# A change to a kernel

A Trainium2 kernel in Tile. Each change is traced through the code before it is run; then its result is given, and at the end why.

## The inputs

From the reference program:

~~~python
kernel_name = 'mk_adaln_d1_jaxref_r4_04c994'
~~~

The reference program's inputs, by name, type and shape:

~~~text
L0_attn_hidden_states: float32 [4, 512, 512]
L0_attn_Wq: float32 [512, 384]
L0_attn_Wk: float32 [512, 384]
L0_attn_Wv: float32 [512, 768]
L0_attn_Wa: float32 [512, 6]
L0_attn_Wb: float32 [512, 6]
L0_attn_Wg: float32 [512, 768]
L0_attn_Wo: float32 [768, 512]
L0_attn_conv_wq: float32 [384, 4]
L0_attn_conv_wk: float32 [384, 4]
L0_attn_conv_wv: float32 [768, 4]
L0_attn_A_log: float32 [6]
L0_attn_dt_bias: float32 [6]
L0_attn_norm_weight: float32 [128]
L0_ffn_w_gate: float32 [2048, 512]
L0_ffn_w_up: float32 [2048, 512]
L0_ffn_w_down: float32 [512, 2048]
L0_c: float32 [4, 512]
L0_wmod: float32 [512, 3072]
~~~

## The kernel

This version passes the check below. Lines that stand in the diff are not repeated here, as marked.

~~~python
from contextlib import ExitStack
import concourse.bass as bass
import concourse.tile as tile
from concourse import mybir
from concourse.masks import make_identity
from concourse._compat import with_exitstack
F32 = mybir.dt.float32
AF = mybir.ActivationFunctionType
ALU = mybir.AluOpType
AX = mybir.AxisListType
PSUM = bass.MemoryType.PSUM
DRAM = bass.MemoryType.DRAM
P = 128
B, T, D = 4, 512, 512
H, DK, DV = 6, 64, 128
FF = 2048
NT = T // P
C = 64
NC = T // C
S = 32
# ... lines 21 to 26 stand in the diff
FAR = -30000.0
NEVER = -3.0e38
@with_exitstack
def adaln_block(
    ctx: ExitStack,
    tc: tile.TileContext,
    x: bass.AP,
    w_q: bass.AP,
    w_k: bass.AP,
    w_v: bass.AP,
    w_ab: bass.AP,
    w_g: bass.AP,
    w_o: bass.AP,
    conv_q: bass.AP,
    conv_k: bass.AP,
    conv_v: bass.AP,
    a_log: bass.AP,
    dt_bias: bass.AP,
    norm_weight: bass.AP,
    w_gate_t: bass.AP,
    w_up_t: bass.AP,
    w_down_t: bass.AP,
    c_t: bass.AP,
    w_mod: bass.AP,
    out: bass.AP,
):
    nc = tc.nc
# ... lines 54 to 60 stand in the diff
    ident = const.tile([P, P], F32, name="ident")
    make_identity(nc, ident)
    eps = const.tile([P, 1], F32, name="eps")
# ... lines 64 to 77 stand in the diff
    pool.memset(blk[C:P, C:P], 1.0)
    upto = wpool.tile([P, P], F32, name="upto")
    pool.affine_select(
        out=upto, in_=blk, pattern=[[1, P]], compare_op=ALU.is_ge, fill=0.0, base=0,
        channel_multiplier=-1,
    )
    start = wpool.tile([P, NC, C + 1], F32, name="start")
    pool.memset(start, NEVER)
    for par in range(2):
        v = start[par * C : (par + 1) * C, par::2, 1:]
        pool.memset(v, 0.0)
        pool.affine_select(
# ... lines 90 to 96 stand in the diff
                t[lo : lo + C, :, 1, :], ident[lo : lo + C, None, lo : lo + C].broadcast_to([C, NT, C])
            )
    kpad = stat.tile([P, 2, NC, C], F32, name="kpad")
    pool.memset(kpad, 0.0)
    qpad = stat.tile([P, 2, NC + 1, C], F32, name="qpad")
    pool.memset(qpad, 0.0)
    for u in range(2):
        us = slice(u * C, (u + 1) * C)
        pool.tensor_copy(qpad[us, u, NC, :], ident[us, us])
    inv_t = [stat.tile([P, NC, 2, C], F32, name=f"inv_t{i}") for i in range(2)]
    for t in inv_t:
        pool.memset(t, 0.0)
    t11 = stat.tile([P, NC, 2, S], F32, name="t11")
    t22 = stat.tile([P, NC, 2, S], F32, name="t22")
    pool.memset(t11, 0.0)
    pool.memset(t22, 0.0)
    xs_ = stat.tile([P, NC, 2, C], F32, name="xs_")
    pool.memset(xs_, 0.0)
    for par in range(2):
        r0 = par * C + S
        pool.tensor_copy(
            xs_[r0 : r0 + S, :, par, S:], ident[r0 : r0 + S, None, r0 : r0 + S].broadcast_to([S, NC, S])
        )
    sc8 = [stat.tile([P, H, NC], F32, name=f"sc8_{i}") for i in range(2)]
    y8 = [stat.tile([P, H, NC], F32, name=f"y8_{i}") for i in range(2)]
    for i in range(2):
        pool.memset(sc8[i], 1.0)
        pool.memset(y8[i], 0.0)
    gd = [dr.tile([H, NC, C + 1], F32, name=f"gd{i}", bufs=1) for i in range(2)]
    yd = [dr.tile([H, NC, C], F32, name=f"yd{i}", bufs=1) for i in range(2)]
    far = stat.tile([H, NC, 1], F32, name="far")
    pool.memset(far, FAR)
    for t in gd:
# ... lines 130 to 136 stand in the diff
            pt = pm[:, : KD * B].rearrange("p (t b) -> p t b", b=B)
            for t in range(KD):
                for k in range(KD):
                    pe.matmul(
                        pt[:, t, :], wm[:, k, t * P : (t + 1) * P], sc_t[:, k, :],
                        start=(k == 0), stop=(k == KD - 1),
                    )
            vec.tensor_scalar_add(mod_t[:, MOD[j]], pt, 1.0 if j in (1, 4) else 0.0)
            return
        for k in range(KD):
            pe.matmul(pm[:B, :], sc_t[:, k, :], wm[:, k, :], start=(k == 0), stop=(k == KD - 1))
        val = w2.tile([P, D], F32, tag="acc", bufs=3, name=f"val{j}")[:B]
        vec.tensor_copy(val, pm[:B, :])
        mag = w2.tile([P, D], F32, tag="tmp", bufs=2, name=f"mag{j}")[:B]
        vec.scalar_tensor_tensor(mag, val, -1.0, val, ALU.mult, ALU.max)
        vec.tensor_scalar(val, val, 0.0, 2.0, ALU.is_ge, ALU.mult)
        vec.tensor_scalar_add(val, val, -1.0)
        vec.scalar_tensor_tensor(mag, mag, 0.25, val, ALU.max, ALU.mult)
        sp.dma_start(gate_d[j // 3], mag)
    modulation(1)
    modulation(0)
    def load(pool_, src, n, name, **kw):
        t = pool_.tile([P, KD, n], F32, name=name, **kw)
        sp.dma_start(t, src.rearrange("(k p) f -> p k f", p=P))
        return t
# ... lines 162 to 174 stand in the diff
        sp.dma_start(cw[nm], src.rearrange("(n p) i -> p n i", p=P))
    neg_a = wpool.tile([P, H], F32, name="neg_a")
    sp.dma_start(neg_a, a_log.partition_broadcast(P))
    act.activation(neg_a, neg_a, AF.Exp)
    pool.tensor_scalar(neg_a, neg_a, -1.0, None, ALU.mult)
    dtb = wpool.tile([P, H], F32, name="dtb")
# ... lines 181 to 219 stand in the diff
                pe.matmul(
                    pv[:, c, :], ht[:, k, c * P : (c + 1) * P], wab[:, k, :],
                    start=(k == 0), stop=(k == KD - 1),
                )
        def small(nm):
            return w2.tile([P, H, NT], F32, tag=nm, bufs=1, name=f"{nm}{b}")
        z, e, t, t2, s, beta = (small(n) for n in ("z", "e", "t", "t2", "s", "beta"))
        gy = w2.tile([P, 2, H, NT], F32, tag="gy", bufs=1, name=f"gy{b}")
        g, y = gy[:, 0], gy[:, 1]
        vec.tensor_tensor(
            z, pv[:, :, 0:H].rearrange("p c h -> p h c"),
            dtb[:, :, None].broadcast_to([P, H, NT]), ALU.add,
        )
        act.activation(beta, pv[:, :, H : 2 * H].rearrange("p c h -> p h c"), AF.Exp, scale=-1.0)
        vec.tensor_scalar_add(beta, beta, 1.0)
        vec.reciprocal(beta, beta)
        vec.scalar_tensor_tensor(e, z, -1.0, z, ALU.mult, ALU.max)
        act.activation(e, e, AF.Exp, scale=-1.0)
        vec.tensor_scalar_add(t, e, 2.0)
        vec.reciprocal(t, t)
        vec.tensor_mul(t, t, e)
        vec.tensor_mul(t2, t, t)
        vec.tensor_scalar_mul(s, t2, 1.0 / 17.0)
        for n in (15.0, 13.0, 11.0, 9.0, 7.0, 5.0, 3.0):
            vec.scalar_tensor_tensor(s, s, 1.0 / n, t2, ALU.add, ALU.mult)
        vec.scalar_tensor_tensor(s, s, 1.0, t, ALU.add, ALU.mult)
        vec.tensor_scalar_max(z, z, 0.0)
        vec.scalar_tensor_tensor(s, s, 2.0, z, ALU.mult, ALU.add)
        vec.tensor_tensor(g, s, neg_a[:, :, None].broadcast_to([P, H, NT]), ALU.mult)
# ... lines 249 to 255 stand in the diff
            for par in range(2):
                r = slice(par * C, (par + 1) * C)
                pool.tensor_scalar(dst[r, :, par::2], src[r], f, None, ALU.mult)
        pgt = ps.tile([P, 512], F32, tag="tr", bufs=1, name=f"pgt{b}")
        pe.transpose(pgt[: 2 * n, :P], gyf, ident)
        gyt = w2.tile([2 * n, P], F32, tag="gyt", bufs=1, name=f"gyt{b}")
        act.copy(gyt, pgt[: 2 * n, :P])
        sp.dma_start(
            gd[b % 2].rearrange("h (c a) i -> (h c) a i", a=2)[:, :, 1:],
            gyt[:n].rearrange("p (a i) -> p a i", a=2),
        )
        sp.dma_start(yd[b % 2].rearrange("h (c a) i -> (h c) (a i)", a=2), gyt[n:])
    def conv_silu(w, col, taps, tcol, ht, nm):
        pp = ps.tile([P, T], F32, tag="mm", name=f"pp_{nm}")
        for k in range(KD):
            pe.matmul(
                pp, w[:, k, col * P : (col + 1) * P], ht[:, k, :], start=(k == 0), stop=(k == KD - 1)
            )
        acc = w2.tile([P, T], F32, tag="acc", bufs=3, name=f"acc_{nm}")
        act.activation(acc, pp, AF.Copy, scale=taps[:, tcol, TAPS - 1 : TAPS])
        for i in range(1, TAPS):
            vec.scalar_tensor_tensor(
                acc[:, i:], pp[:, : T - i], taps[:, tcol, TAPS - 1 - i : TAPS - i], acc[:, i:],
                ALU.mult, ALU.add,
            )
        act.activation(acc, acc, AF.Silu)
        return acc
# ... lines 283 to 289 stand in the diff
        return sq
    ex, at = {}, {}
# ... lines 292 to 302 stand in the diff
                ef, ef, start.rearrange("p c i -> p (c i)"), FAR, ALU.add, ALU.max
            )
            act.activation(ef, ef, AF.Exp)
            pool.tensor_tensor(
                e[:, :, 1:], e[:, :, 1:], sc8[b % 2][:, h, :, None].broadcast_to([P, NC, C]), ALU.mult
            )
            ex[b, h] = e
        yield
        r = unit_norm(kt, 1.0, f"k{n}")
        kf = k_[:, :, 0::2, :]
        vec.tensor_mul(
            kf, kt.rearrange("p (c a i) -> p c a i", a=2, i=C), r.rearrange("p (c a i) -> p c a i", a=2, i=C)
        )
        for u in range(2):
# ... lines 317 to 328 stand in the diff
                    start=True, stop=True,
                )
            vec.tensor_tensor(
                a[:, u * NT : (u + 1) * NT].rearrange("p g a i -> p (g a) i"),
                pa.rearrange("p c (a i) -> p (c a) i", a=2), ex[b, 2 * p + u][:, :, 1:], ALU.mult,
            )
        half = H * NT * 4 // NP
        for r in range(4):
            rows = slice(r * S, (r + 1) * S)
            sp.dma_start(
                ad[b][p * half : (p + 1) * half].rearrange("(g r) j i -> r j g i", r=4)[r],
                a[rows, :, r // 2, (r % 2) * S : (r % 2 + 1) * S],
            )
# ... lines 342 to 350 stand in the diff
        yield
        for j in range(1, S - 1):
            m = S - 1 - j
            v = tmp[:, : m * j].rearrange("p (i c) -> p i c", c=j)
            vec.tensor_tensor(
                v, pm[:, j, j + 1 :, None].broadcast_to([n, m, j]),
                t[:, j : j + 1, :j].broadcast_to([n, m, j]), ALU.mult,
            )
            vec.tensor_add(t[:, j + 1 :, :j], t[:, j + 1 :, :j], v)
            if j % 5 == 0:
                yield
        vec.tensor_copy(pm, t.rearrange("p i c -> p c i"))
        td[b] = dr.tile([n, S, S], F32, tag="td", name=f"td{b}")
        ttd[b] = dr.tile([n, S, S], F32, tag="ttd", name=f"ttd{b}")
        sp.dma_start(td[b], t)
# ... lines 366 to 390 stand in the diff
            h = 2 * p + u
            for par in range(2):
                sp.dma_start(
# ... lines 394 to 400 stand in the diff
            us = slice(u * C, (u + 1) * C)
            eng = vec if u == 0 else pool
            eng.tensor_mul(
                qpad[us, u, :NC, :], qt[us].rearrange("p (c i) -> p c i", i=C),
                r[us].rearrange("p (c i) -> p c i", i=C),
            )
        yield
        vts = []
        for u in range(2):
            vts.append(conv_silu(wv, u, cw["v"], 2 * p + u, ht, f"v{n}_{u}"))
            yield
        rs = []
        for half in range(2):
            rt = w2.tile([P, 2, 2, 2, DV], F32, tag="r", bufs=3, name=f"r{n}_{half}")
            pvt = ps.tile([P, 2, 2, P], F32, tag="tr", bufs=1, name=f"pvt{n}_{half}")
            for u in range(2):
                for c in range(2):
                    cs = slice((2 * half + c) * P, (2 * half + c + 1) * P)
                    pe.transpose(pvt[:, u, c, :], vts[u][:, cs], ident)
            for par in range(2):
                rows = slice(par * C, (par + 1) * C)
                act.activation(
                    rt[rows, :, par].rearrange("p c u v -> p u c v"), pvt[rows], AF.Copy, scale=-1.0
                )
            if half == 0:
                pool.memset(rt[C:P, 0, 0], 0.0)
            rs.append(rt)
        yield
        ls, yk = {}, {}
        for u in range(2):
# ... lines 431 to 442 stand in the diff
                    l[:, :, 1:3, :], pcr[:, :, :, 0, :],
                    e[:, cs, 1:].rearrange("p (c a) i -> p c a i", a=2), ALU.mult,
                )
                vec.tensor_tensor(
                    l[:, :, 0:4:3, :], pcr[:, :, :, 1, :],
                    e[:, cs, C : C + 1].rearrange("p (c a) i -> p c a i", a=2).broadcast_to([P, 2, 2, C]),
                    ALU.mult,
                )
                y = w2.tile([P, 4, C], F32, tag="yk", bufs=4, name=f"yk{n}_{u}_{half}")
                vec.tensor_tensor(
                    y, pc[:, :, 1, :], y8[b % 2][:, h, cs, None].broadcast_to([P, 4, C]), ALU.mult
                )
                ls[u, half], yk[u, half] = l, y
            yield
        sg = w2.tile([P, 2, T], F32, tag="sg", bufs=1, name=f"sg{n}")
        for u in range(2):
            pg = ps.tile([P, T], F32, tag="mm", name=f"pg{n}_{u}")
            for k in range(KD):
                pe.matmul(
                    pg, wg[:, k, u * DV : (u + 1) * DV], ht[:, k, :], start=(k == 0), stop=(k == KD - 1)
                )
            act.activation(sg[:, u, :], pg, AF.Silu)
            yield
        it = inv_t[(NP * b + p) % 2]
        third = H * NT * 4 // NP
        tb, ttb = (
            t[b][p * third : (p + 1) * third].rearrange("(g r) i c -> r i g c", r=4) for t in (td, ttd)
        )
        for par in range(2):
            r0 = par * C
# ... lines 473 to 490 stand in the diff
                    pw[:, c], yk[u, half][:, 2 * i : 2 * i + 2, :], it[:, u * NT + c],
                    start=True, stop=True,
                )
            gs = slice(u * NT, (u + 1) * NT)
            vec.tensor_copy(it[C:P, gs, 0, :], pw[0:C, :, 0, :])
            act.copy(it[0:C, gs, 1, :], pw[C:P, :, 1, :])
        yield
        return dict(b=b, p=p, r=rs, l=ls, it=it, sg=sg)
    def scan(st, ot):
        b, p = st["b"], st["p"]
        n = f"{b}_{p}"
        rs, it = st["r"], st["it"]
        for half in range(2):
            o = w2.tile([P, 2, 2, DV], F32, tag="o", bufs=2, name=f"o{n}_{half}")
            for i in range(4):
                c = 4 * half + i
                t, par = divmod(i, 2)
# ... lines 508 to 518 stand in the diff
                        start=True, stop=True,
                    )
                if c < NC - 1:
                    nh, ni = divmod(c + 1, 4)
# ... lines 523 to 529 stand in the diff
            vec.tensor_reduce(ms, osq, AX.X, ALU.add)
            act.activation(ms, ms, AF.Sqrt, scale=1.0 / DV, bias=eps)
            vec.reciprocal(ms, ms)
            pool.tensor_tensor(of, of, ms[:, :, None].broadcast_to([P, 4, DV]), ALU.mult)
            pot = ps.tile([P, 2, 2, P], F32, tag="tr", bufs=1, name=f"pot{n}_{half}")
            for u in range(2):
                for t in range(2):
                    pe.transpose(pot[:, u, t, :], o[:, t, u, :], ident)
            hs = slice(half * 2 * P, (half + 1) * 2 * P)
            vec.scalar_tensor_tensor(
                ot[:, 2 * p : 2 * p + 2, hs], pot.rearrange("p u t v -> p u (t v)"), nw,
                st["sg"][:, :, hs], ALU.mult, ALU.mult,
# ... lines 542 to 573 stand in the diff
        if p == 0:
            outs[b] = w1.tile([P, H, T], F32, tag="ot", name=f"ot{b}")
# ... lines 576 to 662 stand in the diff
    import concourse.bacc as bacc
    from concourse.bass_utils import run_bass_kernel_spmd
    a = {k: np.asarray(v) for k, v in inputs.items()}
    laid_out = [
        ("x", a[_PRE + "hidden_states"]),
        ("w_q", a[_PRE + "Wq"]),
        ("w_k", a[_PRE + "Wk"]),
        ("w_v", a[_PRE + "Wv"]),
        ("w_ab", np.concatenate([a[_PRE + "Wa"], a[_PRE + "Wb"]], axis=1)),
        ("w_g", a[_PRE + "Wg"]),
        ("w_o", a[_PRE + "Wo"]),
        ("conv_q", a[_PRE + "conv_wq"]),
        ("conv_k", a[_PRE + "conv_wk"]),
        ("conv_v", a[_PRE + "conv_wv"]),
        ("a_log", a[_PRE + "A_log"]),
        ("dt_bias", a[_PRE + "dt_bias"]),
        ("norm_weight", a[_PRE + "norm_weight"]),
        ("w_gate_t", a["L0_ffn_w_gate"].T),
        ("w_up_t", a["L0_ffn_w_up"].T),
        ("w_down_t", a["L0_ffn_w_down"].T),
        ("c_t", a["L0_c"].T),
        ("w_mod", a["L0_wmod"]),
    ]
    nc = bacc.Bacc("TRN2", target_bir_lowering=False, num_devices=1)
    arrays, args = {}, []
    for name, v in laid_out:
        v = np.ascontiguousarray(v)
        arrays[f"in_{name}_dram"] = v
        args.append(
            nc.dram_tensor(f"in_{name}_dram", v.shape, mybir.dt.from_np(v.dtype), kind="ExternalInput").ap()
        )
    out = nc.dram_tensor("out_dram", (B, T, D), F32, kind="ExternalOutput").ap()
    with tile.TileContext(nc) as tc:
        adaln_block(tc, *args, out)
    r = run_bass_kernel_spmd(nc, [arrays], core_ids=[0])
    return r.results[0]["out_dram"]
~~~

## The check

Each version is built for the chip and then run in the instruction-level simulator with its race detector on. The run must end, and the outputs must be finite and agree with the reference within bounds. A version can fail by a data race, a semaphore race, a deadlock, NaN or inf, wrong values, a read of memory that it has not written, or a refusal by the build. The simulator fills memory that was never written with NaN and refuses most reads of bytes that still belong to an earlier tile. Tile gives a tile its slot at its first write; tiles of one tag take their slots in the order in which the code first writes them, while other ready work may be reordered; a deadlock over slots is found when the kernel is built. The race detector takes semaphore waits and drains, with what follows from them, as order. Queue order serves between TensorE's matmuls and transposes, except in the row-tile case below; on another engine it does not order a compute instruction's write after an earlier compute instruction's read, whatever the distance. It also counts as data races, when nothing orders them, two engines on one PSUM bank and 32-partition quadrant, reads included; two matmuls from different row tiles of one tiling mode into one bank and quadrant; and two Pool instructions in which different Q7 cores both read or both write the same 16 partitions, the cores being counted from each operand's start partition. A wait on an engine's compute instruction covers its earlier compute instructions. Most reads of SBUF or PSUM bytes last written under another tensor's name are refused, padding included.

## Change 1, to the kernel above

~~~diff
--- before.py
+++ after.py
@@ -21,6 +21,7 @@
 KD = D // P
 NP = H // 2
 NF = FF // P
+NQ = 4
 TAPS = 4
 EPS = 1e-5
 G_FLOOR = -1000.0
@@ -54,7 +55,6 @@
     vec, act, pool, pe, sp = nc.vector, nc.scalar, nc.gpsimd, nc.tensor, nc.sync
     const = ctx.enter_context(tc.tile_pool(name="const", bufs=1))
     dram = ctx.enter_context(tc.tile_pool(name="dram", bufs=1, space=DRAM))
-    xmid = [dram.tile([T, D], F32, name=f"xmid{b}") for b in range(B)]
     gate_d = dram.tile([2, B, D], F32, name="gate_d")
     sc_t = const.tile([P, KD, B], F32, name="sc_t")
     sp.dma_start(sc_t, c_t.rearrange("(k p) b -> p k b", p=P))
@@ -64,14 +64,13 @@
     pool.memset(eps, EPS)
     mod_t = const.tile([P, 4, KD, B], F32, name="mod_t")
     MOD = {0: 0, 1: 1, 3: 2, 4: 3}
-    attn = ExitStack()
-    wpool = attn.enter_context(tc.tile_pool(name="wpool", bufs=1))
-    stat = attn.enter_context(tc.tile_pool(name="stat", bufs=1))
-    big = attn.enter_context(tc.tile_pool(name="big", bufs=2))
-    w1 = attn.enter_context(tc.tile_pool(name="w1", bufs=1))
-    w2 = attn.enter_context(tc.tile_pool(name="w2", bufs=2))
-    dr = attn.enter_context(tc.tile_pool(name="dr", bufs=2, space=DRAM))
-    ps = attn.enter_context(tc.tile_pool(name="ps", bufs=2, space=PSUM))
+    wpool = ctx.enter_context(tc.tile_pool(name="wpool", bufs=1))
+    stat = ctx.enter_context(tc.tile_pool(name="stat", bufs=1))
+    w1 = ctx.enter_context(tc.tile_pool(name="w1", bufs=1))
+    w2 = ctx.enter_context(tc.tile_pool(name="w2", bufs=2))
+    fp = ctx.enter_context(tc.tile_pool(name="fp", bufs=2))
+    dr = ctx.enter_context(tc.tile_pool(name="dr", bufs=2, space=DRAM))
+    ps = ctx.enter_context(tc.tile_pool(name="ps", bufs=2, space=PSUM))
     blk = wpool.tile([P, P], F32, name="blk")
     pool.memset(blk, 0.0)
     pool.memset(blk[0:C, 0:C], 1.0)
@@ -90,7 +89,7 @@
             out=v, in_=v, pattern=[[0, NC // 2], [1, C]], compare_op=ALU.is_equal, fill=NEVER,
             base=0, channel_multiplier=-1,
         )
-    ki = [stat.tile([P, NT, 3, C], F32, name=f"ki{i}") for i in range(4)]
+    ki = [stat.tile([P, NT, 3, C], F32, name=f"ki{i}") for i in range(NP)]
     for t in ki:
         for lo in (0, C):
             pool.tensor_copy(
@@ -130,7 +129,7 @@
         sp.dma_start(t[:, :, 0:1], far)
     act.activation(sc_t, sc_t, AF.Silu)
     def modulation(j):
-        wm = big.tile([P, KD, D], F32, tag="big", name=f"wm{j}")
+        wm = w1.tile([P, KD, D], F32, tag=f"ht{j % 2}", name=f"wm{j}")
         sp.dma_start(wm, w_mod[:, j * D : (j + 1) * D].rearrange("(k p) f -> p k f", p=P))
         pm = ps.tile([P, 512], F32, tag="mm", name=f"pm{j}")
         if j in MOD:
@@ -162,13 +161,12 @@
     def load_x(b):
         ts = []
         for c in range(NT):
-            t = w2.tile([P, D], F32, tag="xt", bufs=4, name=f"xt{b}_{c}")
+            t = w2.tile([P, D], F32, tag="xn", bufs=4, name=f"xt{b}_{c}")
             sp.dma_start(t, x[b, c * P : (c + 1) * P, :])
             ts.append(t)
         return ts
     x0 = load_x(0)
     wab = load(wpool, w_ab, 2 * H, "wab")
-    wk = load(wpool, w_k, H * DK, "wk")
     cw = {}
     for nm, src, n in (("q", conv_q, NP), ("k", conv_k, NP), ("v", conv_v, H)):
         cw[nm] = wpool.tile([P, n, TAPS], F32, name=f"conv_{nm}")
@@ -181,39 +179,40 @@
     sp.dma_start(dtb, dt_bias.partition_broadcast(P))
     nw = wpool.tile([P, 1], F32, name="nw")
     sp.dma_start(nw, norm_weight.rearrange("(p o) -> p o", o=1))
-    wq = load(wpool, w_q, H * DK, "wq")
-    wo = wpool.tile([P, H, D], F32, name="wo")
-    sp.dma_start(wo, w_o.rearrange("(h p) f -> p h f", p=P))
-    def gate_rows(wp, which, b):
-        g = wp.tile([P, D], F32, tag="gate", bufs=1, name=f"gate{which}_{b}")
+    def gate_rows(which, b):
+        g = w1.tile([P, D], F32, tag=f"gate{which}", name=f"gate{which}_{b}")
         sp.dma_start(g, gate_d[which, b].partition_broadcast(P))
         return g
-    def normed_t(pp, wp, hp, b, which, xts, inplace):
-        ht = hp.tile([P, KD, T], F32, tag="big", name=f"ht{which}_{b}")
+    def normed_t(b, which, xts):
+        ht = w1.tile([P, KD, T], F32, tag=f"ht{which}", name=f"ht{which}_{b}")
+        xns = []
         for c in range(NT):
             xt = xts[c]
-            st = wp.tile([P, vec.BN_STATS_DIM], F32, tag="st", name=f"st{which}_{b}_{c}")
+            st = w2.tile([P, vec.BN_STATS_DIM], F32, tag="st", name=f"st{which}_{b}_{c}")
             vec.bn_stats(st, xt)
-            mv = wp.tile([P, vec.BN_AGGR_DIM], F32, tag="mv", name=f"mv{which}_{b}_{c}")
+            mv = w2.tile([P, vec.BN_AGGR_DIM], F32, tag="mv", name=f"mv{which}_{b}_{c}")
             vec.bn_aggr(mv, st)
-            rstd = wp.tile([P, 1], F32, tag="rstd", name=f"rstd{which}_{b}_{c}")
+            rstd = w2.tile([P, 1], F32, tag="rstd", name=f"rstd{which}_{b}_{c}")
             act.activation(rstd, mv[:, 1:2], AF.Sqrt, bias=eps)
             vec.reciprocal(rstd, rstd)
-            xn = xt if inplace else wp.tile([P, D], F32, tag="xn", name=f"xn{which}_{b}_{c}")
+            xn = xt
+            if which == 1:
+                xn = w2.tile([P, D], F32, tag="xn", bufs=4, name=f"xn{b}_{c}")
             vec.tensor_scalar(xn, xt, mv[:, 0:1], rstd, ALU.subtract, ALU.mult)
-            pt = pp.tile([P, KD, P], F32, tag="tr", bufs=1, name=f"pxt{which}_{b}_{c}")
-            for k in range(KD):
-                pe.transpose(pt[:, k, :], xn[:, k * P : (k + 1) * P], ident)
-            for k in range(KD):
-                act.activation(
-                    ht[:, k, c * P : (c + 1) * P], pt[:, k, :], AF.Identity,
-                    bias=mod_t[:, 2 * which, k, b : b + 1],
-                    scale=mod_t[:, 2 * which + 1, k, b : b + 1],
-                )
+            xns.append(xn)
+            yield
+        for k in range(KD):
+            pt = ps.tile([P, NT, P], F32, tag="tr", bufs=1, name=f"pxt{which}_{b}_{k}")
+            for c in range(NT):
+                pe.transpose(pt[:, c, :], xns[c][:, k * P : (k + 1) * P], ident)
+            act.activation(
+                ht[:, k, :], pt.rearrange("p c i -> p (c i)"), AF.Identity,
+                bias=mod_t[:, 2 * which, k, b : b + 1], scale=mod_t[:, 2 * which + 1, k, b : b + 1],
+            )
             yield
         return ht
     def head_scalars(b, ht):
-        pab = ps.tile([P, 512], F32, tag="prep", name=f"pab{b}")
+        pab = ps.tile([P, 512], F32, tag="mm", name=f"pab{b}")
         pv = pab[:, : NT * 2 * H].rearrange("p (c h) -> p c h", h=2 * H)
         for c in range(NT):
             for k in range(KD):
@@ -249,7 +248,7 @@
         vec.tensor_scalar_max(g, g, G_FLOOR)
         n = H * NT
         gyf = gy.rearrange("p a h c -> p (a h c)")
-        pd = ps.tile([P, 512], F32, tag="prep", name=f"pd{b}")
+        pd = ps.tile([P, 512], F32, tag="mm", name=f"pd{b}")
         pe.matmul(pd[:, :n], upto, gyf[:, :n], start=True, stop=True)
         act.activation(gyf[:, n:], pd[:, :n], AF.Exp)
         for dst, src, f in ((sc8[b % 2], beta, -1.0), (y8[b % 2], y, 1.0)):
@@ -283,7 +282,7 @@
     def unit_norm(t, scale, nm):
         sq = w2.tile([P, T], F32, tag="sq", bufs=1, name=f"sq_{nm}")
         pool.tensor_mul(sq, t, t)
-        pn = ps.tile([P, T], F32, tag="prep", name=f"pn_{nm}")
+        pn = ps.tile([P, T], F32, tag="mm", name=f"pn_{nm}")
         pe.matmul(pn, blk, sq, start=True, stop=True)
         act.activation(sq, pn, AF.Sqrt, scale=scale)
         vec.reciprocal(sq, sq)
@@ -292,11 +291,12 @@
     ad, td, ttd = {}, {}, {}
     def keys(b, p, ht):
         n = f"{b}_{p}"
-        k_ = ki[(NP * b + p) % 4]
-        kt = conv_silu(wk, p, cw["k"], p, ht, f"k{n}")
+        k_ = ki[p]
+        wk = load(w2, w_k[:, p * P : (p + 1) * P], P, f"wk{n}", tag="wkq")
+        kt = conv_silu(wk, 0, cw["k"], p, ht, f"k{n}")
         for u in range(2):
             h = 2 * p + u
-            e = w2.tile([P, NC, C + 1], F32, tag="ex", bufs=7, name=f"ex{b}_{h}")
+            e = w2.tile([P, NC, C + 1], F32, tag="ex", bufs=H, name=f"ex{b}_{h}")
             ef = e.rearrange("p c i -> p (c i)")
             sp.dma_start(ef, gd[b % 2][h].rearrange("c i -> (c i)").partition_broadcast(P))
             vec.tensor_tensor_scan(
@@ -317,12 +317,12 @@
             us = slice(u * C, (u + 1) * C)
             pool.tensor_copy(kpad[us, u].rearrange("p (c a) i -> p c a i", a=2), kf[us])
         yield
-        a = w2.tile([P, NC, 2, C], F32, tag="at", bufs=4, name=f"at{n}")
+        a = w2.tile([P, NC, 2, C], F32, tag="at", bufs=NP, name=f"at{n}")
         at[b, p] = a
         if p == 0:
             ad[b] = dr.tile([H * NT * 4, S, S], F32, tag="ad", name=f"ad{b}")
         for u in range(2):
-            pa = ps.tile([P, NT, P], F32, tag="prep", name=f"pa{n}_{u}")
+            pa = ps.tile([P, NT, P], F32, tag="mm", name=f"pa{n}_{u}")
             for c in range(NT):
                 pe.matmul(
                     pa[:, c, :], kpad[:, u, 2 * c : 2 * c + 2, :], k_[:, c, 0::2, :],
@@ -342,9 +342,9 @@
         yield
     def inverses(b):
         n = H * NT * 4
-        pm = w1.tile([n, S, S], F32, tag="pm", name=f"pm_{b}")
+        pm = w2.tile([P, S, S], F32, tag="r", bufs=3, name=f"pm_{b}")[:n]
         sp.dma_start(pm, ad[b])
-        t = w1.tile([n, S, S], F32, tag="ti", name=f"ti_{b}")
+        t = w2.tile([P, S, S], F32, tag="r", bufs=3, name=f"ti_{b}")[:n]
         tmp = w1.tile([n, S * S // 4], F32, tag="tip", name=f"tip_{b}")
         vec.tensor_copy(t, pm.rearrange("p j i -> p i j"))
         vec.memset(t.rearrange("p i j -> p (i j)")[:, :: S + 1], 1.0)
@@ -366,25 +366,20 @@
         sp.dma_start(ttd[b], pm)
         yield
     hts = {}
-    def ahead(b, part):
-        if part == 0:
-            xts = x0 if b == 0 else load_x(b)
-            hts[b] = yield from normed_t(ps, w2, big, b, 0, xts, True)
-            head_scalars(b, hts[b])
-            if b == 0:
-                for j in (2, 3, 4, 5):
-                    modulation(j)
-            yield
-            yield from keys(b, 0, hts[b])
-        elif part == 1:
-            yield from keys(b, 1, hts[b])
-            yield from keys(b, 2, hts[b])
-        else:
-            yield from inverses(b)
+    def first_part(b):
+        hts[b] = yield from normed_t(b, 0, x0 if b == 0 else load_x(b))
+        head_scalars(b, hts[b])
+        if b == 0:
+            for j in (2, 3, 4, 5):
+                modulation(j)
+        yield
+        for p in range(NP):
+            yield from keys(b, p, hts[b])
     def prepare(b, p):
         n = f"{b}_{p}"
         ht = hts[b]
-        k_ = ki[(NP * b + p) % 4]
+        k_ = ki[p]
+        wq = load(w2, w_q[:, p * P : (p + 1) * P], P, f"wq{n}", tag="wkq")
         wv = load(w2, w_v[:, p * 2 * DV : (p + 1) * 2 * DV], 2 * DV, f"wv{n}", tag="wvg", bufs=3)
         wg = load(w2, w_g[:, p * 2 * DV : (p + 1) * 2 * DV], 2 * DV, f"wg{n}", tag="wvg", bufs=3)
         for u in range(2):
@@ -394,7 +389,7 @@
                     ex[b, h][(1 - par) * C : (2 - par) * C, par::2, 1:],
                     yd[b % 2][h, par::2, :].partition_broadcast(C),
                 )
-        qt = conv_silu(wq, p, cw["q"], p, ht, f"q{n}")
+        qt = conv_silu(wq, 0, cw["q"], p, ht, f"q{n}")
         yield
         r = unit_norm(qt, float(DK), f"q{n}")
         for u in range(2):
@@ -431,12 +426,12 @@
             h = 2 * p + u
             e = ex[b, h]
             for half in range(2):
-                pc = ps.tile([P, 4, 2, C], F32, tag="prep", name=f"pc{n}_{u}_{half}")
+                pc = ps.tile([P, 4, 2, C], F32, tag="mm", name=f"pc{n}_{u}_{half}")
                 for i in range(4):
                     c = 4 * half + i
                     lhs = k_[:, c // 2, c % 2 : c % 2 + 2, :]
                     pe.matmul(pc[:, i], lhs, qpad[:, u, c : NC + 1 : NC - c, :], start=True, stop=True)
-                l = w2.tile([P, 2, 4, C], F32, tag="l", bufs=6, name=f"l{n}_{u}_{half}")
+                l = w2.tile([P, 2, 4, C], F32, tag="l", bufs=5, name=f"l{n}_{u}_{half}")
                 cs = slice(4 * half, 4 * half + 4)
                 pcr = pc.rearrange("p (c a) s i -> p c a s i", a=2)
                 vec.tensor_tensor(
@@ -473,18 +468,18 @@
             sp.dma_start(t11[r0 : r0 + S, :, par, :], tb[2 * par])
             sp.dma_start(t22[r0 + S : r0 + C, :, par, :], ttb[2 * par + 1])
             sp.dma_start(it[r0 : r0 + S, :, par, :S], ttb[2 * par])
-        px = ps.tile([P, NC, 2, S], F32, tag="prep", name=f"px{n}")
+        px = ps.tile([P, NC, 2, S], F32, tag="mm", name=f"px{n}")
         for g in range(NC):
             pe.matmul(px[:, g], at[b, p][:, g], t11[:, g], start=True, stop=True)
         act.copy(xs_[:, :, :, :S], px)
         yield
-        pxt = ps.tile([P, NC, 2, S], F32, tag="prep", name=f"pxt{n}")
+        pxt = ps.tile([P, NC, 2, S], F32, tag="mm", name=f"pxt{n}")
         for g in range(NC):
             pe.matmul(pxt[:, g], xs_[:, g], t22[:, g], start=True, stop=True)
         act.copy(it[:, :, :, S:], pxt)
         yield
         for u in range(2):
-            pw = ps.tile([P, NT, 2, C], F32, tag="prep", name=f"pw{n}_{u}")
+            pw = ps.tile([P, NT, 2, C], F32, tag="mm", name=f"pw{n}_{u}")
             for c in range(NT):
                 half, i = divmod(c, 2)
                 pe.matmul(
@@ -508,11 +503,11 @@
                 tok = slice(par * C, (par + 1) * C)
                 cha = slice((1 - par) * C, (2 - par) * C)
                 r = rs[half][:, t, par]
-                pf = ps.tile([P, 2, DV], F32, tag="seq", bufs=3, name=f"pf{n}_{c}")
+                pf = ps.tile([P, 2, DV], F32, tag="seq", bufs=2, name=f"pf{n}_{c}")
                 for u in range(2):
                     pe.matmul(pf[:, u], it[:, u * NT + c // 2], r[:, u], start=True, stop=True)
                 act.copy(r[tok], pf[tok])
-                pm = ps.tile([P, 2, DV], F32, tag="seq", bufs=3, name=f"pm{n}_{c}")
+                pm = ps.tile([P, 2, DV], F32, tag="seq", bufs=2, name=f"pm{n}_{c}")
                 for u in range(2):
                     pe.matmul(
                         pm[:, u], st["l"][u, half][:, t, 2 * par : 2 * par + 2, :], r[:, u],
@@ -523,7 +518,7 @@
                     vec.tensor_copy(rs[nh][tok, ni // 2, ni % 2], pm[tok])
                 act.copy(o[tok, t], pm[cha])
                 yield
-            osq = w2.tile([P, 4, DV], F32, tag="osq", bufs=1, name=f"osq{n}_{half}")
+            osq = w2.tile([P, 4, DV], F32, tag="sq", bufs=1, name=f"osq{n}_{half}")
             of = o.rearrange("p t u v -> p (t u) v")
             pool.tensor_mul(osq, of, of)
             ms = w2.tile([P, 4], F32, tag="ms", name=f"ms{n}_{half}")
@@ -542,32 +537,95 @@
             )
             yield
     def project(b, ot):
-        ga = gate_rows(w2, 0, b)
+        ga = gate_rows(0, b)
+        wos = []
+        for p in range(NP):
+            t = w2.tile([P, 2, D], F32, tag="wvg", bufs=3, name=f"wo{b}_{p}")
+            sp.dma_start(t, w_o[p * 2 * DV : (p + 1) * 2 * DV, :].rearrange("(h p) f -> p h f", p=P))
+            wos.append(t)
+        mids[b] = []
         for c in range(NT):
-            xr = w2.tile([P, D], F32, tag="xt", bufs=4, name=f"xr{b}_{c}")
-            sp.dma_start(xr, x[b, c * P : (c + 1) * P, :])
+            xm = fp.tile([P, D], F32, tag="xm", bufs=4, name=f"xm{b}_{c}")
+            sp.dma_start(xm, x[b, c * P : (c + 1) * P, :])
             pw = ps.tile([P, D], F32, tag="mm", name=f"pwo{b}_{c}")
             for h in range(H):
                 pe.matmul(
-                    pw, ot[:, h, c * P : (c + 1) * P], wo[:, h, :], start=(h == 0), stop=(h == H - 1)
+                    pw, ot[:, h, c * P : (c + 1) * P], wos[h // 2][:, h % 2, :],
+                    start=(h == 0), stop=(h == H - 1),
                 )
             tmp = w2.tile([P, D], F32, tag="tmp", bufs=2, name=f"tmpa{b}_{c}")
             vec.tensor_mul(tmp, pw, ga)
-            pool.tensor_add(tmp, tmp, xr)
-            sp.dma_start(xmid[b][c * P : (c + 1) * P, :], tmp)
-            yield
+            pool.tensor_add(xm, xm, tmp)
+            mids[b].append(xm)
+            yield
+    def feed_forward(b):
+        xm = mids[b]
+        ht = yield from normed_t(b, 1, xm)
+        gb = gate_rows(1, b)
+        hids, wdn = {}, {}
+        def down(q):
+            for c in range(NT):
+                pd = ps.tile([P, D], F32, tag="ffn", bufs=3, name=f"pd{b}_{q}_{c}")
+                for i in range(NQ):
+                    pe.matmul(
+                        pd, hids[q, i][:, c * P : (c + 1) * P], wdn[q, i // 2][:, i % 2, :],
+                        start=(i == 0), stop=(i == NQ - 1),
+                    )
+                tmp = w2.tile([P, D], F32, tag="tmp", bufs=2, name=f"tmpf{b}_{q}_{c}")
+                vec.tensor_mul(tmp, pd, gb)
+                pool.tensor_add(xm[c], xm[c], tmp)
+                if q == NF // NQ - 1:
+                    sp.dma_start(out[b, c * P : (c + 1) * P, :], xm[c])
+                yield
+        for i in range(NF):
+            q, j = divmod(i, NQ)
+            cs = slice(i * P, (i + 1) * P)
+            w = fp.tile([P, 2, KD, P], F32, tag="fw", bufs=3, name=f"wgu{b}_{i}")
+            for a, src in enumerate((w_gate_t, w_up_t)):
+                sp.dma_start(w[:, a], src[:, cs].rearrange("(k p) f -> p k f", p=P))
+            if j % 2 == 1:
+                wd = fp.tile([P, 2, D], F32, tag="fwd", bufs=2, name=f"wdn{b}_{i}")
+                sp.dma_start(
+                    wd, w_down_t[(i - 1) * P : (i + 1) * P, :].rearrange("(j p) d -> p j d", p=P)
+                )
+                wdn[q, j // 2] = wd
+            pgu = []
+            for a in range(2):
+                pj = ps.tile([P, T], F32, tag="ffn", bufs=3, name=f"pgu{b}_{i}_{a}")
+                for k in range(KD):
+                    pe.matmul(pj, w[:, a, k, :], ht[:, k, :], start=(k == 0), stop=(k == KD - 1))
+                pgu.append(pj)
+            hid = fp.tile([P, T], F32, tag="hid", bufs=6, name=f"hid{b}_{i}")
+            act.activation(hid, pgu[0], AF.Silu)
+            vec.tensor_mul(hid, hid, pgu[1])
+            hids[q, j] = hid
+            yield
+            if j == 0 and q > 0:
+                yield from down(q - 1)
+        yield from down(NF // NQ - 1)
+    mids = {}
+    def stepped(gens):
+        got = [None] * len(gens)
+        left = dict(enumerate(gens))
+        while left:
+            for i, gen in list(left.items()):
+                try:
+                    next(gen)
+                except StopIteration as e:
+                    got[i] = e.value
+                    del left[i]
+                    continue
+                yield
+        return got
     def together(gens, steps):
-        got = [None] * len(gens)
         left = dict(enumerate(gens))
         while left:
             for i, gen in list(left.items()):
                 try:
                     for _ in range(steps[i]):
                         next(gen)
-                except StopIteration as e:
-                    got[i] = e.value
+                except StopIteration:
                     del left[i]
-        return got
     outs = {}
     def second_half(st):
         b, p = st["b"], st["p"]
@@ -576,87 +634,23 @@
         yield from scan(st, outs[b])
         if p == NP - 1:
             yield from project(b, outs[b])
-    def chain(*gens):
-        for g in gens:
-            yield from g
-    together([chain(*(ahead(0, i) for i in range(3)))], (1,))
-    ready = together([prepare(0, 0)], (1,))[0]
-    for i in range(B * NP):
-        b, p = divmod(i, NP)
-        gens, steps = [second_half(ready)], [1]
-        if i + 1 < B * NP:
-            gens.append(prepare(*divmod(i + 1, NP)))
+    def attention(b):
+        yield from first_part(b)
+        ready = yield from stepped([inverses(b), prepare(b, 0)])
+        for p in range(NP):
+            gens = [second_half(ready[-1])]
+            if p + 1 < NP:
+                gens.append(prepare(b, p + 1))
+            ready = yield from stepped(gens)
+    for b in range(B + 1):
+        gens, steps = [], []
+        if b < B:
+            gens.append(attention(b))
+            steps.append(3)
+        if b > 0:
+            gens.append(feed_forward(b - 1))
             steps.append(1)
-        if b + 1 < B:
-            gens.append(ahead(b + 1, p))
-            steps.append(1)
-        if p == NP - 1:
-            together(gens[2:], (1,))
-            gens, steps = gens[:2], steps[:2]
-        got = together(gens, steps)
-        ready = got[1] if len(got) > 1 else None
-    attn.close()
-    def load_ffn(pool_, i):
-        cs = slice(i * P, (i + 1) * P)
-        tiles = []
-        for nm, src in (("wgt", w_gate_t), ("wup", w_up_t)):
-            t = pool_.tile([P, KD, P], F32, name=f"{nm}{i}")
-            sp.dma_start(t, src[:, cs].rearrange("(k p) f -> p k f", p=P))
-            tiles.append(t)
-        t = pool_.tile([P, D], F32, name=f"wdn{i}")
-        sp.dma_start(t, w_down_t[cs, :])
-        return [*tiles, t]
-    with ExitStack() as ffn:
-        fw = ffn.enter_context(tc.tile_pool(name="fw", bufs=1))
-        fh = ffn.enter_context(tc.tile_pool(name="fh", bufs=2))
-        f2 = ffn.enter_context(tc.tile_pool(name="f2", bufs=2))
-        pf_ = ffn.enter_context(tc.tile_pool(name="pf", bufs=3, space=PSUM))
-        def load_mid(b):
-            ts = []
-            for c in range(NT):
-                t = f2.tile([P, D], F32, tag="xt", bufs=8, name=f"xm{b}_{c}")
-                sp.dma_start(t, xmid[b][c * P : (c + 1) * P, :])
-                ts.append(t)
-            return ts
-        xm = load_mid(0)
-        weights = [load_ffn(fw, i) for i in range(NF)]
-        for b in range(B):
-            if b > 0:
-                xm = load_mid(b)
-            ht = together([normed_t(pf_, f2, fh, b, 1, xm, False)], (1,))[0]
-            gb = gate_rows(f2, 1, b)
-            acc = [
-                pf_.tile([P, D], F32, tag=f"acc{c}", bufs=1, name=f"pacc{b}_{c}") for c in range(NT)
-            ]
-            def down(i, hid):
-                for c in range(NT):
-                    pe.matmul(
-                        acc[c], hid[:, c * P : (c + 1) * P], weights[i][2],
-                        start=(i == 0), stop=(i == NF - 1),
-                    )
-            last = None
-            for i in range(NF):
-                pgu = []
-                for j in range(2):
-                    pj = pf_.tile([P, T], F32, tag="mm", name=f"pgu{b}_{i}_{j}")
-                    for k in range(KD):
-                        pe.matmul(
-                            pj, weights[i][j][:, k, :], ht[:, k, :],
-                            start=(k == 0), stop=(k == KD - 1),
-                        )
-                    pgu.append(pj)
-                if last is not None:
-                    down(i - 1, last)
-                hid = f2.tile([P, T], F32, tag="hid", bufs=3, name=f"hid{b}_{i}")
-                act.activation(hid, pgu[0], AF.Silu)
-                vec.tensor_mul(hid, hid, pgu[1])
-                last = hid
-            down(NF - 1, last)
-            for c in range(NT):
-                y = f2.tile([P, D], F32, tag="y", bufs=3, name=f"y{b}_{c}")
-                vec.tensor_mul(y, acc[c], gb)
-                pool.tensor_add(y, y, xm[c])
-                sp.dma_start(out[b, c * P : (c + 1) * P, :], y)
+        together(gens, steps)
 _PRE = "L0_attn_"
 def kernel(**inputs):
     import numpy as np
~~~

### Trace

1. Hunks in order.
 - `NQ = 4` is added. The DRAM `xmid` goes.
 - Pools: `attn` and `big` go; `wpool`, `stat`, `w1`, `w2`, `dr`, `ps` stay open for the whole kernel, and `fp` is new.
 - `ki` drops from 4 tiles to NP=3.
 - `modulation`: `wm` moves from `big` (2 slots) to `w1`, tag `ht{j % 2}` (bufs=1).
 - `load_x` uses tag `xn`, 4 slots. `wk`, `wq`, `wo` are loaded per pair under `wkq` and `wvg`.
 - `normed_t`: `ht` under `w1` tag `ht{which}`; transposes grouped by k into `tr`.
 - `prep` PSUM tiles become `mm` (2 banks); `seq` goes from 3 to 2; new `ffn` has 3.
 - `ex` 7→6, `at` 4→3, `l` 6→5; `pm_`/`ti_` share `r`; `osq` shares `sq`.
 - `project` keeps `xm` in SBUF; `feed_forward` and `down` become generators; the driver interleaves attention(b) with feed_forward(b-1).

2. PSUM banks: `mm` 2 + `tr` 1 + `seq` 2 + `ffn` 3 = 8. Each tile is at most 2 KiB per partition: `pc` is 4·2·64·4 = 2048, `px` is 8·2·32·4 = 2048. Exactly 8 banks, so it fits.

3. SBUF, in bytes per partition, each tile padded to 32.
 - const: 512+32+64+256 = 864.
 - wpool: 512+512+2080+192+64+64+96+32+32+32 = 3616.
 - stat: ki 9216, kpad 4096, qpad 4608, inv_t 8192, t11+t22 4096, xs_ 4096, sc8+y8 768, far 32 = 35104.
 - w1: ht0+ht1 16384, tip 1024, gates 4096, ot 12288 = 33792.
 - w2: xn 8192, st/mv/rstd about 192, acc 6144, tmp 4096, six smalls 576, gy 192, gyt 512, sq 2048, wkq 4096, ex 12480, at 12288, r 12288, wvg 12288, l 10240, yk 4096, o 4096, sg 4096, ms 64 = 97984.
 - fp: xm 8192, fw 12288, fwd 8192, hid 12288 = 40960.
 - Total 212320. The Trainium skill's SBUF page gives about 208 KiB usable. It fits by about 500 bytes, provided the omitted lines add no large tag. No refusal follows from the printed lines.

4. `r` with 3 slots. inverses(b) writes `pm_` and `ti_` first; prepare(b,0) then writes rt half 0 in the third slot, and rt half 1 waits for one of the two. Does inverses wait on prepare? It reads `ad[b]` from `keys` and writes `td`/`ttd`; nothing there comes from prepare(b,0). pvt half 1 would hold `tr` meanwhile, but inverses uses no PSUM. The wait ends.

5. `l` with 5 slots. prepare(p+1) takes the spare one, then those freed by scan half 0 (`l[0,0]`, `l[1,0]`); the fourth waits for scan half 1. Scan half 1 uses `seq`, `rs`, `it`, and no `mm`. `pot` half 1 follows pvt in `tr` order, and pvt half 1 waits for rs[0] of pair p, free after c=3. No cycle.

6. `sq` with one slot: in prepare, unit_norm's `sq` ends at the `qpad` multiplies, whose earlier readers are the pc matmuls of the previous prepare; in keys it ends at the `kf` multiply. `osq` ends at the `ms` reduce. Closed.

7. `xn` with 4 slots. For b ≥ 1, attention(b) writes its four xt first, then feed_forward(b-1) asks for four xn. The xt tiles are freed by pxt0 k=0..3, which need only `tr` and ht0_b; pxt1 comes later in code order. Closed by the order of the two generators.

8. `w1` tags `ht0` and `ht1`, one slot each. Before the loop, `modulation(1)` takes ht1 (wm1) and `modulation(0)` takes ht0 (wm0). Both are released after their matmuls. Then first_part(0) runs `hts[b] = yield from normed_t(b, 0, ...)`: `ht = w1.tile([P, KD, T], F32, tag=f"ht{which}", ...)` with which=0 is tag `ht0`. Its first write is the Identity activation for k=0, which takes the slot wm0 freed.

9. Next in first_part(0): head_scalars, then `for j in (2, 3, 4, 5): modulation(j)`. For j=2, `tag=f"ht{j % 2}"` is `ht0`, the slot held by ht0_0. Is ht0_0 finished by then? No: `yield from keys(b, p, hts[b])` follows, where conv_silu reads `ht[:, k, :]`, and prepare(0,p) reads it for q, v, gate through p=2. So the DMA into wm2 must wait for the last of these reads, the `pg` matmuls of prepare(0,2).

10. Can those reads happen before wm2 is loaded? They need PSUM tiles under `mm`: `pp = ps.tile([P, T], F32, tag="mm", ...)`. In modulation(2), `pm = ps.tile([P, 512], F32, tag="mm", name=f"pm{j}")` stands earlier in code. Tiles of one tag are first written in code order, so pp_k0_0 cannot take its bank before pm2's first matmul. That matmul is `pe.matmul(pm[:B, :], sc_t[:, k, :], wm[:, k, :], ...)` and reads wm2.

11. The cycle: wm2's DMA waits for ht0_0's release; that release waits for the matmul into pp_k0_0 and later ones; pp_k0_0 waits behind pm2 in `mm`; pm2 waits for wm2. A free second `mm` bank does not help, because order within the tag is what blocks. The `acc` tag gives a second cycle: val2 (`tag="acc"`) precedes acc_k0_0. wm4 would also ask for ht0.

12. Could the earlier form have run? There `big` had 2 slots: ht0_0 held one and wm2..wm5 passed in turn through the other. That spare slot is gone. For odd j, ht1 is free since wm1 ended and ht1_0 is written only in feed_forward(0), so wm3 and wm5 are no obstacle. Only the even ones collide.

13. Remaining places, briefly. `hid` with 6 slots: hids of q-1 (4) plus the first of q (1) before down(q-1), so 5 live. `ffn` with 3: pgu pair, then pd, each freed by its own vector or activation reads. `fwd` with 2: the first pair of q is loaded at j=1, after down(q-1) at j=0. `xm` with 4: xm{b} waits for feed_forward(b-1)'s output DMA, which needs nothing of project(b) except `tmp`, freed once the preceding add has run. In `project` the pool add into xm waits for an xm slot only through the load DMA; the tmp tiles of project stand in code order with those of down, and tmpa is freed only after xm is loaded. With a 3:1 stepping this could be tight, but the ratio of total steps is not fully traced, so it stays a lesser suspicion.

14. Ranking. Steps 9 to 11 give a slot cycle in the first batch, independent of schedule, resting on code order within `mm` and the single `ht0` slot. It is found while the kernel is built. Space fits by a small margin and no race or stale read is met before it. The forecast is a deadlock over slots.

Verdict before the run: it deadlocks (chance of passing: 5 in 100).

### Result

The version deadlocked.

~~~text
DeadlockException: Deadlock detected!
Tile wm2_332 (needed by I-333, InstDMACopy from kernel.py::133) is waiting for a slot of tag 'ht0' of pool 'w1' (bufs=1); all of that tag's slots are held by ht0_0_215.
Tile wm5_387 (needed by I-388, InstDMACopy from kernel.py::133) is waiting for a slot of tag 'ht1' of pool 'w1' (bufs=1); all of that tag's slots are held by wm3_347.
Tile wk0_2_501 (needed by I-502, InstDMACopy from kernel.py::159) is waiting for a slot of tag 'wkq' of pool 'w2' (bufs=2); all of that tag's slots are held by wk0_0_402, wk0_1_452.
Tile wg0_1_797 (needed by I-798, InstDMACopy from kernel.py::159) is waiting for a slot of tag 'wvg' of pool 'w2' (bufs=3); all of that tag's slots are held by wg0_0_560, wv0_0_558, wv0_1_795.
Tile wgu0_3_2052 (needed by I-2053, InstDMACopy from kernel.py::585) is waiting for a slot of tag 'fw' of pool 'fp' (bufs=3); all of that tag's slots are held by wgu0_0_1891, wgu0_1_1954, wgu0_2_2007.
Tile wdn0_5_2339 (needed by I-2340, InstDMACopy from kernel.py::588) is waiting for a slot of tag 'fwd' of pool 'fp' (bufs=2); all of that tag's slots are held by wdn0_1_1957, wdn0_3_2055.
Tile xm1_0_2946 (needed by I-2947, InstDMACopy from kernel.py::549) is waiting for a slot of tag 'xm' of pool 'fp' (bufs=4); all of that tag's slots are held by xm0_0_1410, xm0_1_1422, xm0_2_1434, xm0_3_1446.
If the tiles on a line above must be live at the same time, raise bufs= for their tag or give some of them another tag.
  line 689, in kernel: with tile.TileContext(nc) as tc:
~~~

## Trying a fix

Steps 9 to 11 found it: wm2_332 waits for `ht0`, held by ht0_0_215. `ht1` is idle until feed_forward(0), so every wm belongs there. Step 13's suspicion also holds: at 3:1, project(1) takes both `tmp` slots before down(3) can free xm0_0 for xm1_0; 2:1 reverses that.

~~~diff
--- before.py
+++ after.py
@@ -130,5 +130,5 @@
     act.activation(sc_t, sc_t, AF.Silu)
     def modulation(j):
-        wm = w1.tile([P, KD, D], F32, tag=f"ht{j % 2}", name=f"wm{j}")
+        wm = w1.tile([P, KD, D], F32, tag="ht1", name=f"wm{j}")
         sp.dma_start(wm, w_mod[:, j * D : (j + 1) * D].rearrange("(k p) f -> p k f", p=P))
         pm = ps.tile([P, 512], F32, tag="mm", name=f"pm{j}")
@@ -647,5 +647,5 @@
         if b < B:
             gens.append(attention(b))
-            steps.append(3)
+            steps.append(2)
         if b > 0:
             gens.append(feed_forward(b - 1))
~~~

Each wm reaches its last matmul before the next asks for `ht1`. feed_forward has 40 yields; attention's printed yields before project number 92, and left-out ones only add. At 2:1, down(3) therefore precedes project and no `tmp` cycle forms. No space or bank is added. Remaining risks are the SBUF margin of about 500 bytes, the late waits on `l` and `sg`, and a Pool core conflict in the new order. Chance of passing: 77 in 100.

The patched version passed the check.

The pass confirms that both patched lines together leave no ring over slots and that the SBUF total fits; neither hunk was tested alone, and the patched version was not run on a chip. For the check, the patch cures the fault. It gives up the overlap of wm0's load with wm1's matmuls, which keeping wm0 on `ht0` would save. In code order, attention's last eight rounds now stand without feed-forward work; at 3 to 1 it was the last eight rounds of `feed_forward` that stood without attention's. The try speaks of left-out yields, but there are none: every line of the kernel stands in the listing or in the diff, so 92 and 40 are full counts.

## Why change 1 failed

A tile may wait for a slot only if at least one holder's remaining readers do not themselves wait, through another tag or otherwise, for that tile's consumers. The order within `mm` and `acc` follows from Tile giving slots of a tag in code order. Before the change `big` had two slots for the first ring. Against the ring over `xm` and `tmp`, attention was finished before the feed-forward part began, and `xmid` in DRAM carried the result between them.

On a chip. The build stops while the instructions are being ordered, so no program exists and nothing reaches a chip.

The trace in hindsight. Steps 8 to 11 decided it, with the right tag, holder and ring.

Step 13 left project against feed_forward as a lesser suspicion over `xm` and `tmp`. The printed yields settle it. They give `attention(1)` 96 steps with `project(1)` in the last four, so at 3 to 1 it falls in rounds 31 and 32, while `down(3)` is steps 37 to 40 of `feed_forward(0)`. `tmpa1_0` and `tmpa1_1` then hold both `tmp` slots until their `xm` tiles are loaded, and the `tmpf0_3_0` that must precede the release of `xm0_0` stands behind them. The new tag of `wm` alone would not remove this ring (not run).

In the patched version `project(1)` starts no earlier than round 47, after `feed_forward(0)` has ended in round 40. That safety rests on the step ratio: a change in either count of yields has to be checked against it. Step 3's proviso about omitted lines is not needed: all the tiles stand in the listing or in the diff, and they sum to 212320 bytes. The pass shows that the space suffices.

To carry over. When a scratch tile is moved onto a single-slot tag, list every holder of that tag at each call, and check whether the holder's remaining readers need slots of another tag that the scratch tile's own consumers take first, or wait for those consumers in any other way. Where two generators share a tag, count their steps to find which one takes its slots first.
